# A change to a kernel

A Trainium2 kernel in raw Bass. Each change is traced through the code before it is run; then its result is given, and at the end why.

## The inputs

The reference program's inputs, by name, type and shape:

~~~text
x: float32 [6250, 128]
src: int32 [206250]
dst: int32 [206250]
edge_type_9: int32 [206250]
L0_gnn_W: float32 [128, 128]
L0_gnn_b: float32 [128]
L1_gnn_W_msg: float32 [128, 128]
L1_gnn_b_msg: float32 [128]
L1_gnn_edge_embed: float32 [9, 128]
L1_gnn_W_ih: float32 [384, 128]
L1_gnn_W_hh: float32 [384, 128]
L1_gnn_b_ih: float32 [384]
L1_gnn_b_hh: float32 [384]
~~~

## The kernel

This version passes the check below. Parts that the changes do not touch are left out, as marked.

~~~python
import numpy as np
from contextlib import ExitStack, contextmanager
import concourse.bass as bass
from concourse import mybir
F32, F16, I32, I16 = mybir.dt.float32, mybir.dt.float16, mybir.dt.int32, mybir.dt.int16
ALU = mybir.AluOpType
ACT = mybir.ActivationFunctionType
AX = mybir.AxisListType.X
N, D, E, TYPES = 6250, 128, 206250, 9
LO = 125
BLOCKS = N // LO
EPS = 1e-5
P = slice(0, LO)
CB = 2
CH = CB * LO
CHUNKS = N // CH
WIN = 2
CHWIN = LO
EDGES_MAX = 128
EDGE = 3 * EDGES_MAX
TA, TB = 3, 3
SLOTS = BLOCKS + TB
WCOLS = WIN * SLOTS
BATCH = 25
BATCHES = CHWIN // BATCH
# ... lines 26 to 33 stand in the diff
HPART = HEADS // LO
CAND = HLEN + 64
PAD = 128
NOWHERE = 8191
STEPS = [(0, 2), (2, 5), (5, 10), (10, 15), (15, 20), (20, 25)]
MAXSTEP = 5
MAGIC = 12582912.0
# ... lines 41 to 54 stand in the diff
Gflat_in Gx_in Gxb Gh0 Gdeg Gdeg_root Gconst Gtab_zero Gsum_zero Gemb_out Gh0_scaled Gtable_out Gtable1_out
Ghist Ghot Gerows Gturned0 Gturned1 Gsum_in0 Gsum_in1 Gadded0 Gadded1 Gindex Grows0 Grows1 Gsums
# ... lines 57 to 60 left out
class Chain:
    def __init__(self, eng, sem):
        self.eng, self.sem, self.base, self.k = eng, sem, 0, 0
    def did(self, ins):
        ins.then_inc(self.sem, 1)
        self.k += 1
# ... lines 67 to 72 stand in the diff
        self.base, self.k = before + steps * i, 0
        yield
        assert self.k == steps, (self.k, steps)
        self.base, self.k = before + steps * times, 0
def over_tiles(eng, body, chain=None, steps=0):
# ... lines 78 to 84 left out
def positive(eng, sem, value):
    if not isinstance(value, int) or value > 0:
        eng.wait_ge(sem, value)
def spread(a, shape):
    return a.unsqueeze(2).broadcast_to(shape)
def gnn(nc, x, edges, dst, dst_heads, w0t, b0, wmt, bm, emb, wiht, whht, bih, bhh, out):
    ctx = ExitStack()
    sems = {name: ctx.enter_context(nc.semaphore(name)) for name in SEMAPHORES}
    def sem(name):
        return sems[name]
    def sb(name, shape, dt):
        return ctx.enter_context(nc.sbuf_tensor(name, shape, dt))
    def dram(name, shape, dt):
        return nc.dram_tensor(name, shape, dt).ap()
    with ctx:
# ... lines 100 to 104 left out
        x_sb = sb("x_sb", [128, BLOCKS, D], F32)
        ring = sb("ring", [128, 2, SLOTS * CH], F16)
        adj = [ring[:, k, :].rearrange("p (h n) -> p h n", n=CH) for k in range(2)]
        ring32 = ring[:, :, :].rearrange("p a n -> p (a n)").bitcast(I32)
        TW = BLOCKS * 2 * D
# ... lines 110 to 117 stand in the diff
        raw = sb("raw", [128, RAW, EDGE], I32)
        raw_edge = raw[:, :, :].rearrange("p g (e k) -> p g k e", k=3)
        fields = sb("fields", [128, FRING, 4, EDGES_MAX], F16)
        F_TA, F_SMALL, F_LO, F_COL = range(4)
# ... lines 122 to 124 left out
        iota_w = sb("iota_w", [128, WCOLS], F16)
        iota_lo = sb("iota_lo", [128, 128], F16)
# ... lines 127 to 132 stand in the diff
        thr1 = sb("thr1", [128, CHUNKS], F32)
        heads_i = sb("heads_i", [LO, HPART], I32)
# ... lines 135 to 143 left out
        flags = sb("flags", [128, 4], F32)
        flag_i = sb("flag_i", [1, 1], I32)
        xsum = sb("xsum", [128, BLOCKS], F32)
        xvar = sb("xvar", [128, BLOCKS], F32)
        nmean = sb("nmean", [128, BLOCKS], F32)
        deg = sb("deg", [128, BLOCKS], F32)
        degm = sb("degm", [128, BLOCKS], F32)
        outdeg = sb("outdeg", [128, BLOCKS], F32)
        a0 = sb("a0", [128, BLOCKS], F32)
        c0 = sb("c0", [128, BLOCKS], F32)
# ... lines 154 to 156 left out
        wm_sb = sb("wm_sb", [128, D], F32)
# ... lines 158 to 161 left out
        bg_h = sb("bg_h", [128, 3], F32)
        bg = sb("bg", [128, 2], F32)
# ... lines 164 to 170 stand in the diff
        prs = sb("prs", [128, CB], F32)
        pnm = sb("pnm", [128, CB], F32)
# ... lines 173 to 183 stand in the diff
            a = words[:, at:at + n]
            if len(shape) > 1:
# ... lines 186 to 196 stand in the diff
        msgs, at = carve(words, at, CH)
        nin, at = carve(words, at, CH)
# ... lines 199 to 217 stand in the diff
        out_v = out.rearrange("(p b) f -> p b f", p=LO)
        table_v = table_d.rearrange("(p b) f -> p b f", p=LO)
        XP = 5
        XB = BLOCKS // XP
# ... lines 222 to 228 left out
        rows_in, erows_in, diag, same, lower, sums, before = (cut(k, 128) for k in range(7))
# ... lines 230 to 236 left out
        Gx1s, at = carve(work, 2048, CB, D)
        Gh1s, at = carve(work, at, CB, D)
        Gtbs, at = carve(work, at, CB, D)
        Grz, at = carve(work, at, 2, CH)
        Gaggr, at = carve(work, at, CH)
        Ghst, at = carve(work, at, CH)
        Gmsgs, at = carve(work, at, CH)
        Gnin, at = carve(work, at, CH)
        Gnn, at = carve(work, at, CH)
        Ghnew, at = carve(work, at, CH)
        Gpm2, at = carve(work, at, CB)
        Gzero, at = carve(work, at, 128)
# ... lines 249 to 259 left out
        def blocks(q):
            return slice(CB * q, CB * q + CB)
# ... lines 262 to 269 left out
        def step_of(g):
# ... lines 271 to 276 stand in the diff
            for to, a in ((b0_sb[:, :], b0), (bm_sb[:, :], bm)):
                sp.dma_start(to, a.partition_broadcast(128)).then_inc(sem("weights_in"), 16)
# ... lines 279 to 290 left out
        def sync_build(sp):
            for c in range(CHUNKS):
                if c >= 2:
                    sp.wait_ge(sem("hst"), c - 1)
                    sp.dma_start(h1T_d[c - 2], hst[:, :]).then_inc(sem("h1T_out"), 16)
                sp.wait_ge(sem("evac"), UNITS * (c + 1))
                par = c % 2
# ... lines 298 to 307 left out
                sp.wait_ge(sem("hst"), k + 1)
                sp.dma_start(h1T_d[k], hst[:, :]).then_inc(sem("h1T_out"), 16)
        def sync_h1(sp, m):
            sp.wait_ge(sem("h1T_out"), 16 * CHUNKS)
# ... lines 312 to 335 left out
        def gpsimd_main(gp):
# ... lines 337 to 340 left out
            gp.memset(ident[:, :], 0.0).then_inc(sem("consts0"), 1)
# ... lines 342 to 348 left out
            gp.wait_ge(sem("consts0"), 1)
# ... lines 350 to 355 stand in the diff
                for g in range(*STEPS[m]):
# ... lines 357 to 359 left out
            def run_edges(g):
                gp.wait_ge(sem("run_i"), step_of(g) + 1)
                positive(gp, sem("fields"), g - RAW + 1)
                gp.indirect_dma_start(raw[P, g % RAW, :], None, edges.rearrange("(a n) k -> a (n k)", a=1),
                                      bass.IndirectOffsetOnAxis(run_i[P, g:g + 1], 1)).then_inc(sem(f"runs_in{g % RAW}"), 16)
# ... lines 365 to 375 left out
        def search_scalars(v, ch, m):
            at = slice(*STEPS[m])
            v.wait_ge(sem("counted"), m + 1)
            ch.did(v.tensor_scalar(row[P, at], psCnt[m], -1.0, 0.0, ALU.add, ALU.max))
            ch.wait()
            ch.did(v.tensor_scalar(row[P, at], row[P, at], float(HLEN), None, ALU.mult))
            ch.wait()
            v.tensor_copy(row_i[P, at], row[P, at]).then_inc(sem("rows_i"), 1)
        def search_runs(v, ch, m):
            a, b = STEPS[m]
            at, n = slice(a, b), b - a
            v.wait_ge(sem(f"cand_in{m}"), 16 * n)
            ch.did(v.tensor_tensor(below[P, 0:n, 0:HLEN], cand[P, at, 0:HLEN], spread(thr[P, at], [LO, n, HLEN]),
                                   ALU.is_lt))
            ch.wait()
            ch.did(v.tensor_reduce(cnt[P, at], below[P, 0:n, 0:HLEN], AX, ALU.add))
            ch.wait()
            ch.did(v.tensor_tensor(run0[P, at], row[P, at], cnt[P, at], ALU.add))
            ch.wait()
            v.tensor_scalar(run_i[P, at], run0[P, at], 3.0, None, ALU.mult).then_inc(sem("run_i"), 1)
        def search_odd(v, ch, m):
            a, b = STEPS[m]
            at, n = slice(a, b), b - a
            ch.did(v.tensor_tensor(below[P, 0:n, :], cand[P, at, :], spread(thr1[P, at], [LO, n, CAND]), ALU.is_lt))
# ... lines 400 to 406 stand in the diff
            f_lo, f_col, f_ta, f_small = (fields[P, to, k, :] for k in (F_LO, F_COL, F_TA, F_SMALL))
            for k in range(n):
                v.wait_ge(sem(f"runs_in{(g + k) % RAW}"), 16 * ((g + k) // RAW + 1))
# ... lines 410 to 432 stand in the diff
            ch.did(v.tensor_copy(heads[:, :], heads_i[:, :]))
            v.wait_ge(sem("thresholds"), 1)
            ch.wait()
            def compare(m):
                a, b = STEPS[m]
                positive(v, sem("counted"), m - 1)
# ... lines 439 to 441 left out
                last.then_inc(sem("compared"), 1)
# ... lines 443 to 445 left out
            compare(2)
            search_scalars(v, ch, 1)
# ... lines 448 to 463 stand in the diff
                                   apply_absolute_value=True))
# ... lines 465 to 491 left out
        def scale_rows(v, ch):
# ... lines 493 to 496 left out
            ch.did(v.tensor_tensor(nodes[:, 0, :], run1[P, :], run0[P, 0:CHUNKS], ALU.subtract))
            ch.did(v.tensor_tensor(nodes[:, 1, :], run0[P, 1:CHUNKS + 1], run1[P, :], ALU.subtract))
# ... lines 499 to 505 stand in the diff
            v.wait_ge(sem("g_col"), 1)
            ch.did(v.reciprocal(ginv[:, :], psG))
            v.wait_ge(sem("a_root"), 1)
            ch.did(v.reciprocal(a0[P, :], a0[P, :]))
            ch.wait()
# ... lines 511 to 535 stand in the diff
            ch.did(v.tensor_tensor(
# ... lines 537 to 552 left out
        def post0_x_vector(v, ch, k):
            v.wait_ge(sem("psX"), k + 1)
            v.tensor_tensor(x_sb[P, blocks(k), :], psX, x_sb[P, blocks(k), :], ALU.add).then_inc(sem("x1"), 1)
            v.wait_ge(sem("x1"), k + 1)
            for j in range(CB):
                ch.did(v.bn_stats(pst[P, j, :], x_sb[P, CB * k + j, :]))
            ch.wait()
            for j in range(CB):
                last = v.bn_aggr(pmv[P, j, :], pst[P, j, :])
            last.then_inc(sem("pvar"), 1)
        def post0_norm_vector(v, ch, k):
            v.wait_ge(sem("pstd"), k + 1)
# ... lines 565 to 607 stand in the diff
            if m >= 2:
                v.wait_ge(sem(f"load{slot(m)}_{j}"), 16 * (m // 2))
                v.wait_ge(sem("added"), 4 * (m - 1) + j + 1)
                v.tensor_tensor(into, into, part, ALU.add).then_inc(sem("added"), 1)
            elif m == 1:
                v.wait_ge(sem("added"), j + 1)
                v.tensor_tensor(into, into, part, ALU.add).then_inc(sem("added"), 1)
            else:
                v.tensor_copy(into, part).then_inc(sem("added"), 1)
        def post1_gate_vector(v, ch, m):
            v.wait_ge(sem("psN"), m + 1)
            v.wait_ge(sem("rz"), m + 1)
            positive(v, sem("nn"), m)
            ch.did(v.scalar_tensor_tensor(nin, psN[:, 1, :], bg_h[:, 2:3], rz[:, 0, :], ALU.add, ALU.mult))
            ch.wait()
            v.tensor_tensor(nin, nin, psN[:, 0, :], ALU.add).then_inc(sem("nin"), 1)
        def post1_state_vector(v, ch, m):
            v.wait_ge(sem("nn"), m + 1)
            positive(v, sem("psO"), m)
            ch.did(v.tensor_tensor(hnew, h1c[:, m % 2, :], nn, ALU.subtract))
            ch.wait()
            ch.did(v.tensor_tensor(hnew, rz[:, 1, :], hnew, ALU.mult))
            ch.wait()
            v.tensor_tensor(hnew, nn, hnew, ALU.add).then_inc(sem("hnew"), 1)
        def post1_out_vector(v, m):
            q = chunk(m)
# ... lines 634 to 672 stand in the diff
            positive(act, sem("onehot"), BATCHES * (g - 1))
            for k in range(2):
                act.activation(mch[:, par, k, :, :], spread(psTurn[:, k, :], [128, CHWIN, 2]), ACT.Copy)
            act.activation(mch_s[:, par, 0, :, :], spread(psTurn[:, 2, :], [128, CHWIN, TB]), ACT.Copy)
            for d in range(WIN):
                last = act.activation(mch_s[:, par, 1 + d, :, :], spread(psTurn[:, 3, :], [128, CHWIN, TB]), ACT.Copy)
            last.then_inc(sem("mch"), 1)
        def evacuate(act, c, u):
            act.wait_ge(sem("built"), UNITS * c + u + 1)
# ... lines 682 to 684 left out
            to = lambda k, banks, m: adj[c % 2][:, :, k:k + banks * m].rearrange("p h (b x) -> p h b x", b=banks)
            if n >= UNIT:
                x = WIN * BANKW
                act.activation(to(x * 2 * u, 2, x), ps[:, s:s + 2, 0:x * SLOTS].rearrange("p b (x h) -> p h b x", h=SLOTS),
                               ACT.Copy).then_inc(sem("evac"), 1)
            else:
                for b in range(2):
                    x = WIN * (BANKW if b == 0 else n - BANKW)
                    last = act.activation(to(WIN * (UNIT * u + BANKW * b), 1, x),
                                          ps[:, s + b:s + b + 1, 0:x * SLOTS].rearrange("p b (x h) -> p h b x", h=SLOTS),
# ... lines 695 to 702 stand in the diff
                last.then_inc(sem("h0"), 1)
        def post0_aggr_scalar(act, k):
            act.wait_ge(sem("used0"), k + 1)
            positive(act, sem("psX"), k)
            act.activation(by_block(aggr[:, :]), by_node(psD[k % 2]), ACT.Relu, scale=1.0 / HSCALE)\
               .then_inc(sem("aggr"), 1)
        def post0_std_scalar(act, k):
            act.wait_ge(sem("pvar"), k + 1)
            act.activation(prs[P, :], pmv[P, :, 1], ACT.Sqrt, bias=epst[P, :]).then_inc(sem("pstd"), 1)
        def post0_h1_scalar(act, k):
            act.wait_ge(sem("pnm"), k + 1)
            positive(act, sem("psT"), k)
            for j in range(CB):
                last = act.activation(h1s[P, j, :], x_sb[P, CB * k + j, :], ACT.Relu, bias=pnm[P, j:j + 1],
                                      scale=prs[P, j:j + 1])
            last.then_inc(sem("h1"), 1)
        def post0_hst_scalar(act, k):
            act.wait_ge(sem("psT"), k + 1)
# ... lines 721 to 784 stand in the diff
            act.activation(by_block(msgs), by_node(psD[(CHUNKS + m) % 2]), ACT.Copy, scale=ginv[:, 0:1])\
               .then_inc(sem("msg"), 1)
        def post1_gate_scalar(act, m):
            act.wait_ge(sem("psRZ"), m + 1)
            positive(act, sem("hnew"), m)
            for a in range(2):
                last = act.activation(rz[:, a, :], psRZ[:, a, :], ACT.Sigmoid, bias=bg[:, a:a + 1])
            last.then_inc(sem("rz"), 1)
# ... lines 793 to 817 stand in the diff
            pe.wait_ge(sem("fields"), g + 1)
            positive(pe, sem("mch"), g)
            for k, f in enumerate((F_LO, F_COL, F_TA, F_SMALL)):
                last = pe.matmul(psTurn[:, k, :], fields[P, g % FRING, f, :], identh[P, P], start=True, stop=True)
            last.then_inc(sem("turned"), 1)
        def build_window(pe, c, w):
            b, k = divmod(w, BATCH)
            u, i = divmod(w, UNIT)
            if k == 0:
# ... lines 827 to 833 stand in the diff
                last.then_inc(sem("built"), 1)
            elif k == BATCH - 1:
                last.then_inc(sem("spent"), 1)
        def product0(pe, c, first, last):
            for i in range(first, last):
# ... lines 839 to 841 left out
                if i == 2 * BLOCKS - 1:
                    mm.then_inc(sem("used0"), 1)
        def post0_x_tensor(pe, k):
            pe.wait_ge(sem("aggr"), k + 1)
            positive(pe, sem("tab_lo"), k)
            for j in range(CB):
                last = pe.matmul(psX[:, j, :], aggr[:, LO * j:LO * (j + 1)], w0_sb[:, :], start=True, stop=True)
            last.then_inc(sem("psX"), 1)
        def post0_turn_tensor(pe, k):
            pe.wait_ge(sem("h1"), k + 1)
            for j in range(CB):
                last = pe.transpose(psT[:, LO * j:LO * (j + 1)], h1s[P, j, :], ident[P, P])
            last.then_inc(sem("psT"), 1)
# ... lines 855 to 869 stand in the diff
                        if t == 0:
                            pe.wait_ge(sem("evac"), UNITS)
                        pe.wait_ge(sem("tab0"), 2 * t + 2)
                        product0(pe, 0, 2 * TBATCH * t, 2 * TBATCH * (t + 1))
                    if c >= 2 and w >= 12:
# ... lines 875 to 881 stand in the diff
                        POST0[w](pe, c - 2)
# ... lines 883 to 885 left out
                if c == 1:
                    pe.wait_ge(sem("tab0"), 2 * (BLOCKS // TBATCH))
# ... lines 888 to 895 stand in the diff
        def post1_gates_tensor(pe, m):
# ... lines 897 to 909 left out
        def post1_turn_tensor(pe, m):
            pe.wait_ge(sem("hnew"), m + 1)
            positive(pe, sem("result"), m)
# ... lines 913 to 918 stand in the diff
            pe.wait_ge(sem("tab_lo"), CHUNKS - 1)
            for m in range(CHUNKS):
# ... lines 921 to 923 left out
                else:
                    pe.wait_ge(sem("aggr"), CHUNKS - 1)
                for j, (a, b) in enumerate(PARTS):
                    if m >= 2:
                        pe.wait_ge(sem(f"load{slot(m)}_{j}"), 16 * (m // 2))
                    for h in range(a, b):
                        K = 128 if h < TB else LO
                        if m == 0 and h == CB * (CHUNKS - 1):
                            pe.wait_ge(sem("tab_lo"), CHUNKS)
                        for s in range(2):
                            last = pe.matmul(psD[bank], tabv[1][0:K, h, s, :], adj[slot(m)][0:K, h, :],
# ... lines 935 to 942 stand in the diff
                        post1_turn_tensor(pe, m - 1)
# ... lines 944 to 947 left out
        def general_sync(sp):
            sp.dma_start(flat_e[P, :], edges[0:E, :].rearrange("(p n) k -> p (n k)", p=LO)).then_inc(sem("Gflat_in"), 16)
            sp.dma_start(x_sb[P, :, :], x_v).then_inc(sem("Gx_in"), 16)
# ... lines 951 to 974 left out
        def general_scalar(act):
# ... lines 976 to 983 left out
            for n in range(CHUNKS):
# ... lines 985 to 991 left out
                for j in range(CB):
                    last = act.activation(Gh1s[P, j, :], Gx1s[P, j, :], ACT.Relu, bias=pnm[P, j:j + 1],
                                          scale=prs[P, j:j + 1])
# ... lines 995 to 1151 left out
        def general_tensor(pe):
# ... lines 1153 to 1160 left out
            pe.matmul(GpsHist, zero[P, 0:LO], zero[P, 0:BLOCKS], start=False, stop=True,
                      skip_group_check=True).then_inc(sem("Ghist"), 1)
# ... lines 1163 to 1228 left out
        def _(sp):
# ... lines 1230 to 1234 left out
        def _(act):
# ... lines 1236 to 1239 left out
        def _(gp):
            gpsimd_main(gp)
            branch(gp, general_gpsimd)
# ... lines 1243 to 1250 stand in the diff
        def _(pe):
# ... lines 1252 to 1276 left out
~~~

## The check

Each version is built for the chip and then run in the instruction-level simulator with its race detector on. The run must end, and the outputs must be finite and agree with the reference within bounds. A version can fail by a data race, a semaphore race, a deadlock, NaN or inf, wrong values, a read of memory that it has not written, or a refusal by the build. The simulator fills memory that was never written with NaN and refuses most reads of bytes that still belong to an earlier tile.

## Change 1, to the kernel above

~~~diff
--- before.py
+++ after.py
@@ -26,8 +26,9 @@
 BANKW = 4
 UNIT = 2 * BANKW
 UNITS = (CHWIN + UNIT - 1) // UNIT
+HOTS = 3
 AHEAD = 3
-RAW = 9
+RAW = 6
 FRING = 6
 PARTE = E // LO
 HEADS, HLEN = 1250, 165
@@ -41,14 +42,15 @@
 HSCALE = 4096.0
 PARTS = [(0, 13), (13, 26), (26, 38), (38, BLOCKS)]
 TBATCH = 10
-HALF = 6250
+ON_ACT = 2
+JUNK = 6
 SEMAPHORES = """
 heads_in weights_in emb_rows_in dst_in x_in0 x_in1 x_in2 x_in3 x_in4 ends_set ends_in
 thresholds consts consts0 compared counted rows_i cand_in0 cand_in1 cand_in2 cand_in3 cand_in4 cand_in5 run_i
-runs_in0 runs_in1 runs_in2 runs_in3 runs_in4 runs_in5 runs_in6 runs_in7 runs_in8
+runs_in0 runs_in1 runs_in2 runs_in3 runs_in4 runs_in5
 squares sq_sum wm_norm scaled g_col emb_in sums0 mean0 var0 a_square a_root scale0 h0 tab0 x_b
 fields turned mch onehot built spent evac adj_out0 adj_out1 types_moved
-used0 aggr psX x1 pvar pstd pnm h1 psT hst psM tab_hi tab_lo h1T_out
+used0 aggr psX x1 pvar pstd pnm h1 psT hst psM tab_hi psF tab_lo h1T_out
 used1 added h1c_in0 h1c_in1 msg psRZ psN rz nin nn hnew psO result out
 load0_0 load0_1 load0_2 load0_3 load1_0 load1_1 load1_2 load1_3
 mismatch flag_sum flag_set v_chain
@@ -67,6 +69,8 @@
         return ins
     def wait(self, but=0):
         self.eng.wait_ge(self.sem, self.base + self.k - but)
+    def wait_to(self, k):
+        self.eng.wait_ge(self.sem, self.base + k)
     @contextmanager
     def loop(self, i, times, steps):
         before = self.base + self.k
@@ -110,8 +114,8 @@
         tabs = [sb(f"tab{k}", [128, TW], F16) for k in range(2)]
         tabv = [t[:, :].rearrange("p (h s f) -> p h s f", s=2, f=D) for t in tabs]
         HOT = 128 + WCOLS
-        work = sb("work", [128, HALF], F32)
-        hot = work[:, 0:BATCH * HOT].bitcast(F16).rearrange("p (s k n) -> p s k n", s=2, k=BATCH)
+        work = sb("work", [128, HOTS * BATCH * HOT // 2], F32)
+        hot = work[:, :].bitcast(F16).rearrange("p (s k n) -> p s k n", s=HOTS, k=BATCH)
         lohot = hot[:, :, :, 0:128]
         combo = hot[:, :, :, 128:HOT]
         typehot = hot[:, :, :, LO - BLOCKS:HOT].rearrange("p s k (m h) -> p s k m h", h=SLOTS)[:, :, :, :, BLOCKS:SLOTS]
@@ -127,6 +131,7 @@
         iota_t = sb("iota_t", [128, 1 + WIN, TB], F16)
         ident = sb("ident", [128, 128], F32)
         identh = sb("identh", [128, 128], F16)
+        nidenth = sb("nidenth", [128, 128], F16)
         ones = sb("ones", [128, 128], F32)
         onesh = sb("onesh", [128, 1], F16)
         thr = sb("thr", [128, CHUNKS], F32)
@@ -164,7 +169,6 @@
         gsc = sb("gsc", [128, D], F32)
         ginv = sb("ginv", [128, 1], F32)
         embs = sb("embs", [TYPES, D], F32)
-        embf = sb("embf", [TYPES, D], F32)
         embh = sb("embh", [TYPES, 2, D], F16)
         pst = sb("pst", [128, CB, 6], F32)
         pmv = sb("pmv", [128, CB, 2], F32)
@@ -173,11 +177,11 @@
         h1s = sb("h1s", [128, CB, D], F32)
         aggr = sb("aggr", [128, CH], F32)
         hst = sb("hst", [128, CH], F32)
+        junk = sb("junk", [128, JUNK, D], F16)
         SW = MAXSTEP * CHWIN
-        compared = ring[:, 0, 0:2 * HPART * SW].rearrange("p (s j n) -> p s j n", s=2, j=HPART)
+        compared = tabs[1][:, 0:2 * HPART * SW].rearrange("p (s j n) -> p s j n", s=2, j=HPART)
         second = ring32[:, SLOTS * CH // 2:SLOTS * CH]
         cand = second[:, 0:CHUNKS * CAND].rearrange("p (g n) -> p g n", g=CHUNKS)
-        thr16 = work[:, 0:(CHUNKS * CHWIN + 1) // 2].bitcast(I16)[:, 0:CHUNKS * CHWIN]
         early = tabs[0][:, :].bitcast(F32)
         def carve(words, at, *shape):
             n = int(np.prod(shape))
@@ -186,11 +190,18 @@
                 a = a.rearrange("p (a b) -> p a b", a=shape[0])
             return a, at + n
         raw_dst, at = carve(early.bitcast(I32), 0, PARTE + 1)
-        unsorted, at = carve(early, at, PARTE)
-        below, at = carve(early, at, MAXSTEP, CAND)
+        unsorted = early[:, at:at + PARTE // 2].bitcast(F16)
+        at += PARTE // 2
+        below = early[:, at:at + (MAXSTEP * CAND + 1) // 2].bitcast(F16)[:, 0:MAXSTEP * CAND]\
+            .rearrange("p (g n) -> p g n", g=MAXSTEP)
+        at += (MAXSTEP * CAND + 1) // 2
+        thr16 = early[:, at:at + (CHUNKS * CHWIN + 1) // 2].bitcast(I16)[:, 0:CHUNKS * CHWIN]
+        at += (CHUNKS * CHWIN + 1) // 2
         emb_sb, at = carve(early, at, TYPES, D)
         sq, at = carve(early, at, D)
         gtmp, at = carve(early, at, D)
+        embf, at = carve(early, at, D)
+        embf = embf[0:TYPES, :]
         h0 = tabs[1][:, :].bitcast(F32).rearrange("p (b f) -> p b f", f=D)
         words = raw[:, :, :].rearrange("p g n -> p (g n)").bitcast(F32)
         rz, at = carve(words, 0, 2, CH)
@@ -199,19 +210,20 @@
         nn, at = carve(words, at, CH)
         hnew, at = carve(words, at, CH)
         h1c, at = carve(words, at, 2, CH)
-        counted_n = work[:, :].bitcast(F16)
+        counted_n = work[:, 0:BLOCKS * CH // 2].bitcast(F16)
         counted_v = counted_n.rearrange("p (h n) -> p h n", n=CH)
         ps = ctx.enter_context(nc.psum_tensor("ps", [128, 8, 512], F32))
         psD = [ps[:, 4 + k, 0:CH] for k in range(2)]
         psX = ps[P, 6, 0:CB * D].rearrange("p (b f) -> p b f", f=D)
         psT = ps[:, 6, 0:CH]
-        psM = ps[P, 6, 256:256 + CB * D].rearrange("p (b f) -> p b f", f=D)
+        psM2 = ps[P, 6, 256:256 + CB * D]
+        psM = psM2.rearrange("p (b f) -> p b f", f=D)
         psRZ = ps[:, 0, :].rearrange("p (a n) -> p a n", a=2)[:, :, 0:CH]
         psN = ps[:, 1, :].rearrange("p (a n) -> p a n", a=2)[:, :, 0:CH]
         psO = ps[P, 2, 0:CB * D].rearrange("p (b f) -> p b f", f=D)
         psB = ps[:, 6, 0:128]
         psG = ps[:, 5, 0:1]
-        psCnt = [ps[P, m, 0:b - a] for m, (a, b) in enumerate(STEPS)]
+        psCnt = [ps[P, 4 + m % 2, 8 * m:8 * m + b - a] for m, (a, b) in enumerate(STEPS)]
         psTurn = ps[:, 7, 0:4 * CHWIN].rearrange("p (k w) -> p k w", k=4)
         psFlag = ps[0:1, 7, 508:509]
         x_v = x.rearrange("(p b) f -> p b f", p=LO)
@@ -271,6 +283,7 @@
             return next(m for m, (a, b) in enumerate(STEPS) if a <= g < b)
         def sync_prepare(sp):
             sp.dma_start(heads_i[:, :], dst_heads).then_inc(sem("heads_in"), 16)
+            sp.wait_ge(sem("cand_in0"), 16 * (STEPS[0][1] - STEPS[0][0]))
             for to, a in ((w0_sb, w0t), (wm_sb, wmt), (wih_sb, wiht), (whh_sb, whht), (bg_i, bih), (bg_h, bhh),
                           (embs, emb)):
                 sp.dma_start(to[:, :], a).then_inc(sem("weights_in"), 16)
@@ -350,6 +363,7 @@
             gp.affine_select(out=ident[:, :], in_=ident[:, :], compare_op=ALU.not_equal, fill=1.0, base=0,
                              pattern=[[-1, 128]], channel_multiplier=1).then_inc(sem("consts0"), 1)
             gp.wait_ge(sem("consts0"), 2)
+            gp.tensor_scalar(nidenth[:, :], ident[:, :], -1.0, None, ALU.mult)
             gp.tensor_copy(identh[:, :], ident[:, :]).then_inc(sem("consts"), 1)
             def candidates(m):
                 gp.wait_ge(sem("rows_i"), m + 1)
@@ -400,7 +414,7 @@
             ch.wait()
             ch.did(v.tensor_reduce(cnt1[P, at], below[P, 0:n, :], AX, ALU.add))
             ch.wait()
-        def unpack(v, ch, g, n):
+        def unpack_steps(v, ch, g, n):
             at, to = slice(g % RAW, g % RAW + n), slice(g % FRING, g % FRING + n)
             t_q, t_d, t_t, t_a = (temps[P, k, 0:n * EDGES_MAX].rearrange("p (g e) -> p g e", g=n) for k in range(4))
             e_src, e_dst, e_typ = (raw_edge[P, at, k, :] for k in range(3))
@@ -410,23 +424,33 @@
             ch.did(v.tensor_scalar(t_q, e_src, 1.0 / BLOCKS, 0.5 / BLOCKS - 0.5, ALU.mult, ALU.add))
             ch.did(v.tensor_tensor(t_d, e_dst, spread(thr[P, g:g + n], [LO, n, EDGES_MAX]), ALU.subtract))
             ch.did(v.tensor_scalar(t_t, e_typ, 0.0, float(TYPES - 1), ALU.max, ALU.min))
-            ch.wait()
+            done = ch.k
+            yield
+            ch.wait_to(done)
             positive(v, sem("turned"), g + n - FRING)
             ch.did(v.tensor_scalar(f_lo, t_q, MAGIC, MAGIC, ALU.add, ALU.subtract))
             ch.did(v.tensor_scalar(t_d, t_d, -1.0, float(WIN), ALU.max, ALU.min))
             ch.did(v.tensor_scalar(t_a, t_t, float(TB), None, ALU.is_ge))
-            ch.wait()
+            done = ch.k
+            yield
+            ch.wait_to(done)
             ch.did(v.scalar_tensor_tensor(t_q, f_lo, -float(BLOCKS), e_src, ALU.mult, ALU.add))
             ch.did(v.scalar_tensor_tensor(f_ta, t_t, float(2 * TB), t_a, ALU.is_ge, ALU.add))
             ch.did(v.tensor_scalar(over[P, g:g + n].unsqueeze(2), t_d[:, :, EDGES_MAX - 1:EDGES_MAX], float(WIN), None,
                                    ALU.is_lt))
-            ch.wait()
+            done = ch.k
+            yield
+            ch.wait_to(done)
             ch.did(v.scalar_tensor_tensor(f_col, t_d, float(SLOTS), t_q, ALU.mult, ALU.add))
             ch.did(v.scalar_tensor_tensor(t_t, f_ta, -float(TB), t_t, ALU.mult, ALU.add))
-            ch.wait()
-            ch.did(v.scalar_tensor_tensor(f_small, t_d, float(TB), t_t, ALU.mult, ALU.add))
-            ch.wait()
-            v.sem_inc(sem("fields"), n)
+            done = ch.k
+            yield
+            ch.wait_to(done)
+            v.scalar_tensor_tensor(f_small, t_d, float(TB), t_t, ALU.mult, ALU.add).then_inc(sem("fields"), n)
+            yield
+        def unpack(v, ch, g, n):
+            for _ in unpack_steps(v, ch, g, n):
+                pass
         def vector_prepare(v, ch):
             v.memset(epst[:, :], EPS)
             v.wait_ge(sem("heads_in"), 16)
@@ -448,16 +472,22 @@
             v.wait_ge(sem("consts"), 1)
             search_runs(v, ch, 0)
             compare(3)
+            unpack(v, ch, 0, 1)
+            search_runs(v, ch, 1)
             search_scalars(v, ch, 2)
-            search_runs(v, ch, 1)
+            return compare
+        def search_on(v, ch, compare):
             compare(4)
             search_scalars(v, ch, 3)
-            unpack(v, ch, 0, 1)
+            search_runs(v, ch, 2)
+            unpack(v, ch, 1, 2)
             compare(5)
-            search_scalars(v, ch, 4)
             v.wait_ge(sem("weights_in"), 144)
             v.tensor_tensor(sq[:, :], wm_sb[:, :], wm_sb[:, :], ALU.mult).then_inc(sem("squares"), 1)
+            search_scalars(v, ch, 4)
+            search_runs(v, ch, 3)
             search_scalars(v, ch, 5)
+            search_runs(v, ch, 4)
         def scale_weights(v, ch):
             v.wait_ge(sem("emb_rows_in"), 16)
             ch.did(v.tensor_reduce(gtmp[:, :], emb_sb.rearrange("p t f -> p f t"), AX, ALU.max,
@@ -499,7 +529,7 @@
             ch.did(v.tensor_reduce(flags[P, 3:4], cnt1[P, :], AX, ALU.max))
             ch.wait()
             ch.did(v.tensor_scalar(degm[P, :], deg[P, :], 1.0, None, ALU.max))
-            v.wait_ge(sem("var0"), 1)
+            v.wait_ge(sem("var0"), BLOCKS)
             ch.did(v.tensor_scalar(a0[P, :], xvar[P, :], 1.0 / D, EPS, ALU.mult, ALU.add))
             ch.wait()
             v.tensor_tensor(a0[P, :], a0[P, :], degm[P, :], ALU.mult).then_inc(sem("a_square"), 1)
@@ -511,25 +541,31 @@
             ch.did(v.tensor_scalar(a0[P, :], a0[P, :], HSCALE, None, ALU.mult))
             ch.wait()
             v.tensor_tensor(c0[P, :], nmean[P, :], a0[P, :], ALU.mult).then_inc(sem("scale0"), 1)
+        def rows_vector(v, t):
+            for b in range(TBATCH * t, TBATCH * (t + 1)):
+                last = v.tensor_scalar(h0[P, b, :], x_sb[P, b, :], a0[P, b:b + 1], c0[P, b:b + 1], ALU.mult, ALU.add)
+            last.then_inc(sem("h0"), 1)
         def split_rows(v, t):
             at = slice(TBATCH * t, TBATCH * t + TBATCH)
             v.wait_ge(sem("h0"), t + 1)
-            v.tensor_copy(tabv[0][P, at, 0, :], h0[P, at, :]).then_inc(sem("tab0"), 1)
+            v.tensor_scalar(tabv[0][P, at, 0, :], h0[P, at, :], 0.0, None, ALU.max).then_inc(sem("tab0"), 1)
             v.wait_ge(sem("tab0"), 2 * t + 1)
-            v.tensor_tensor(tabv[0][P, at, 1, :], h0[P, at, :], tabv[0][P, at, 0, :], ALU.subtract).then_inc(sem("tab0"), 1)
+            v.scalar_tensor_tensor(tabv[0][P, at, 1, :], h0[P, at, :], 0.0, tabv[0][P, at, 0, :], ALU.max,
+                                   ALU.subtract).then_inc(sem("tab0"), 1)
         def add_bias(v, ch, t):
             at = slice(TBATCH * t, TBATCH * t + TBATCH)
             v.wait_ge(sem("h0"), t + 1)
             ch.did(v.tensor_tensor(x_sb[P, at, :], x_sb[P, at, :],
                                    b0_sb[P, :].unsqueeze(1).broadcast_to([LO, TBATCH, D]), ALU.add))
         def onehots(v, ch, c, b):
-            par, s = c % 2, (c + b) % 2
+            par, s = c % 2, (BATCHES * c + b) % HOTS
             if b == 0:
                 v.wait_ge(sem("mch"), c + 1)
-            if b == 1:
-                positive(v, sem("built"), UNITS * c)
+            before, k = divmod(BATCHES * c + b - HOTS, BATCHES)
+            if k == BATCHES - 1:
+                positive(v, sem("built"), UNITS * (before + 1))
             else:
-                positive(v, sem("spent"), (BATCHES - 1) * c + max(b - 1, 0))
+                positive(v, sem("spent"), (BATCHES - 1) * before + k + 1)
             at = slice(BATCH * b, BATCH * (b + 1))
             lo2, col2 = (mch[:, par, k, at, :] for k in range(2))
             even = LO + 1
@@ -565,43 +601,43 @@
             ch.did(v.reciprocal(prs[P, :], prs[P, :]))
             ch.wait()
             v.scalar_tensor_tensor(pnm[P, :], pmv[P, :, 0], -1.0, prs[P, :], ALU.mult, ALU.mult).then_inc(sem("pnm"), 1)
-        def post0_table_vector(v, k):
-            v.wait_ge(sem("tab_hi"), k + 1)
-            v.tensor_tensor(tabv[1][P, blocks(k), 1, :], psM, tabv[1][P, blocks(k), 0, :], ALU.subtract)\
-             .then_inc(sem("tab_lo"), 1)
-        def vector_build(v, ch):
+        def vector_build(v, ch, compare):
             for c in range(CHUNKS):
-                if c == 1:
+                steps = iter(())
+                if c % AHEAD == 1 and c + 2 < CHUNKS:
+                    steps = unpack_steps(v, ch, c + 2, min(AHEAD, CHUNKS - c - 2))
+                for b in range(BATCHES):
+                    onehots(v, ch, c, b)
+                    next(steps, None)
+                    if c == 0 and b == 2:
+                        search_on(v, ch, compare)
+                    if c == 1:
+                        if b == 0:
+                            rows_vector(v, 2)
+                        if b >= 1:
+                            split_rows(v, b - 1)
+                        if b == 3:
+                            rows_vector(v, 3)
+                    if c >= 2 and b == 1:
+                        post0_x_vector(v, ch, c - 2)
+                    if c >= 2 and b == 3:
+                        post0_norm_vector(v, ch, c - 2)
+                next(steps, None)
+                if c == 0:
                     check_sorted(v, ch)
-                    for m in range(2, len(STEPS)):
-                        search_runs(v, ch, m)
+                    search_runs(v, ch, 5)
                     scale_weights(v, ch)
                     for m in range(len(STEPS)):
                         search_odd(v, ch, m)
                     scale_rows(v, ch)
-                if c % AHEAD == AHEAD - 1 and c + 1 < CHUNKS:
-                    unpack(v, ch, c + 1, min(AHEAD, CHUNKS - c - 1))
-                for b in range(BATCHES):
-                    onehots(v, ch, c, b)
-                    if c == 0 and b == 1:
-                        unpack(v, ch, 1, 2)
-                    if c == 1 and b >= 1:
-                        split_rows(v, b - 1)
-                    if c >= 3 and b == 0:
-                        post0_table_vector(v, c - 3)
-                    if c >= 2 and b == 1:
-                        post0_x_vector(v, ch, c - 2)
-                    if c >= 2 and b == 2:
-                        post0_norm_vector(v, ch, c - 2)
                 if c == 1:
+                    rows_vector(v, 4)
                     split_rows(v, 4)
                     for t in range(BLOCKS // TBATCH):
                         add_bias(v, ch, t)
                     ch.wait()
-            post0_table_vector(v, CHUNKS - 3)
             post0_x_vector(v, ch, CHUNKS - 2)
             post0_norm_vector(v, ch, CHUNKS - 2)
-            post0_table_vector(v, CHUNKS - 2)
         def add_counts(v, m, j):
             a, b = (CH * k for k in PARTS[j])
             part, into = ring[P, slot(m), a:b], counted_n[P, a:b]
@@ -634,39 +670,46 @@
             v.wait_ge(sem("psO"), m + 1)
             v.tensor_tensor(x_sb[P, blocks(q), :], psO, x_sb[P, blocks(q), :], ALU.add).then_inc(sem("result"), 1)
         def vector_layer1(v, ch):
+            last = CHUNKS - 1
             v.wait_ge(sem("built"), UNITS * CHUNKS)
             for m in range(CHUNKS):
                 if m == 0:
                     add_counts(v, m, 0)
-                    post0_x_vector(v, ch, CHUNKS - 1)
-                    post0_norm_vector(v, ch, CHUNKS - 1)
+                    post0_x_vector(v, ch, last)
+                    post0_norm_vector(v, ch, last)
+                    for j in range(1, 4):
+                        add_counts(v, m, j)
+                    continue
+                if m < last:
+                    add_counts(v, m, 0)
                     add_counts(v, m, 1)
-                    post0_table_vector(v, CHUNKS - 1)
-                    add_counts(v, m, 2)
-                    add_counts(v, m, 3)
-                    continue
-                add_counts(v, m, 0)
-                add_counts(v, m, 1)
                 post1_gate_vector(v, ch, m - 1)
                 add_counts(v, m, 2)
                 post1_state_vector(v, ch, m - 1)
                 add_counts(v, m, 3)
                 post1_out_vector(v, m - 1)
+                if m == last - 1:
+                    add_counts(v, last, 0)
+                    add_counts(v, last, 1)
             v.wait_ge(sem("added"), 4 * CHUNKS)
-            ch.did(v.tensor_reduce(outdeg[P, :], counted_v[P, :, :], AX, ALU.add))
+            for to, other in ((124, 126), (62, 64), (32, 32)):
+                ch.did(v.tensor_tensor(counted_v[P, :, 0:to], counted_v[P, :, 0:to], counted_v[P, :, other:other + to],
+                                       ALU.add))
+                ch.wait()
+            ch.did(v.tensor_reduce(outdeg[P, :], counted_v[P, :, 0:32], AX, ALU.add))
             ch.did(v.tensor_reduce(flags[P, 0:1], over[P, :], AX, ALU.max))
+            ch.did(v.tensor_scalar(flags[P, 3:4], flags[P, 3:4], float(CAND), None, ALU.is_ge))
             ch.wait()
             ch.did(v.tensor_tensor(outdeg[P, :], outdeg[P, :], deg[P, :], ALU.not_equal))
-            ch.did(v.tensor_scalar(flags[P, 3:4], flags[P, 3:4], float(CAND), None, ALU.is_ge))
             ch.wait()
             ch.did(v.tensor_reduce(flags[P, 2:3], outdeg[P, :], AX, ALU.max))
             ch.wait()
             v.tensor_reduce(over[P, 0:1], flags[P, :], AX, ALU.add).then_inc(sem("mismatch"), 1)
-            post1_gate_vector(v, ch, CHUNKS - 1)
+            post1_gate_vector(v, ch, last)
             v.wait_ge(sem("flag_sum"), 1)
             v.tensor_scalar(flag_i[:, :], psFlag, 0.0, None, ALU.is_gt).then_inc(sem("flag_set"), 1)
-            post1_state_vector(v, ch, CHUNKS - 1)
-            post1_out_vector(v, CHUNKS - 1)
+            post1_state_vector(v, ch, last)
+            post1_out_vector(v, last)
         def turn_scalar(act, g):
             par = g % 2
             act.wait_ge(sem("turned"), g + 1)
@@ -695,8 +738,9 @@
                                           ACT.Copy)
                 last.then_inc(sem("evac"), 1)
         def square(act, b):
-            return act.activation(h0[P, b, :], x_sb[P, b, :], ACT.Square, bias=nmean[P, b:b + 1],
-                                  accum_out=xvar[P, b:b + 1])
+            positive(act, sem("var0"), b - JUNK + 1)
+            act.activation(junk[P, b % JUNK, :], x_sb[P, b, :], ACT.Square, bias=nmean[P, b:b + 1],
+                           accum_out=xvar[P, b:b + 1]).then_inc(sem("var0"), 1)
         def scaled_row(act, b):
             last = act.activation(h0[P, b, :], x_sb[P, b, :], ACT.Relu, bias=c0[P, b:b + 1], scale=a0[P, b:b + 1])
             if b % TBATCH == TBATCH - 1:
@@ -721,64 +765,73 @@
             positive(act, sem("psM"), k)
             positive(act, sem("h1T_out"), 16 * k)
             act.activation(hst[:, :], psT, ACT.Copy).then_inc(sem("hst"), 1)
-        def post0_table_scalar(act, k):
+        def post0_high_scalar(act, k):
             act.wait_ge(sem("psM"), k + 1)
             if k == 0:
                 act.wait_ge(sem("tab0"), 2 * (BLOCKS // TBATCH))
             act.activation(tabv[1][P, blocks(k), 0, :], psM, ACT.Copy).then_inc(sem("tab_hi"), 1)
+        def post0_low_scalar(act, k):
+            act.wait_ge(sem("psF"), k + 1)
+            act.activation(tabv[1][P, blocks(k), 1, :], psM, ACT.Copy).then_inc(sem("tab_lo"), 1)
+        def post0_scalar(act, k):
+            post0_aggr_scalar(act, k)
+            post0_std_scalar(act, k)
+            post0_h1_scalar(act, k)
+            post0_hst_scalar(act, k)
+            post0_high_scalar(act, k)
+            post0_low_scalar(act, k)
+        def row_sums(act, k):
+            act.wait_ge(sem(f"x_in{k}"), 32)
+            for b in range(k * XB, (k + 1) * XB):
+                positive(act, sem("sums0"), b - JUNK + 1)
+                act.activation(junk[P, b % JUNK, :], x_sb[P, b, :], ACT.Copy, accum_out=xsum[P, b:b + 1])\
+                   .then_inc(sem("sums0"), 1)
         def scalar_main(act):
+            act.wait_ge(sem("cand_in0"), 16 * (STEPS[0][1] - STEPS[0][0]))
             for k in range(XP):
                 for rows in (slice(0, 112), slice(112, LO)):
                     act.dma_start(x_sb[rows, k * XB:(k + 1) * XB, :], x_v[rows, k * XB:(k + 1) * XB, :])\
                        .then_inc(sem(f"x_in{k}"), 16)
-            for k in range(XP):
-                act.wait_ge(sem(f"x_in{k}"), 32)
-                for b in range(k * XB, (k + 1) * XB):
-                    last = act.activation(h0[P, b, :], x_sb[P, b, :], ACT.Copy, accum_out=xsum[P, b:b + 1])
-            last.then_inc(sem("sums0"), 1)
-            act.wait_ge(sem("sums0"), 1)
-            act.activation(nmean[P, :], xsum[P, :], ACT.Copy, scale=-1.0 / D).then_inc(sem("mean0"), 1)
-            act.wait_ge(sem("mean0"), 1)
-            done = 0
+            turn_scalar(act, 0)
+            row_sums(act, 0)
             for c in range(CHUNKS):
-                if c == 0:
-                    turn_scalar(act, 0)
                 if c == 1:
                     act.wait_ge(sem("a_square"), 1)
                     act.activation(a0[P, :], a0[P, :], ACT.Sqrt).then_inc(sem("a_root"), 1)
                     act.wait_ge(sem("scale0"), 1)
-                    for b in range(TBATCH):
+                    for b in range(ON_ACT * TBATCH):
                         scaled_row(act, b)
                 if c >= 2:
                     post0_aggr_scalar(act, c - 2)
                 for u in range(UNITS):
                     evacuate(act, c, u)
-                    if u == (2 if c else 10) and c + 1 < CHUNKS:
+                    if u == (2 if c else 9) and c + 1 < CHUNKS:
                         turn_scalar(act, c + 1)
                     if c == 0:
-                        for b in range(4 * u, min(4 * u + 4, BLOCKS)):
-                            last = square(act, b)
-                        if u == 13:
-                            last.then_inc(sem("var0"), 1)
+                        if 1 <= u <= 4:
+                            row_sums(act, u)
+                        if u == 5:
+                            act.wait_ge(sem("sums0"), BLOCKS)
+                            act.activation(nmean[P, :], xsum[P, :], ACT.Copy, scale=-1.0 / D).then_inc(sem("mean0"), 1)
+                            act.wait_ge(sem("mean0"), 1)
+                        if 6 <= u:
+                            for b in range(5 * (u - 6), 5 * (u - 5)):
+                                square(act, b)
+                        if u == 15:
                             act.wait_ge(sem("sq_sum"), 1)
                             act.activation(gsc[:, :], psB, ACT.Sqrt).then_inc(sem("wm_norm"), 1)
-                    if c == 1:
-                        for b in range(TBATCH + 3 * u, min(TBATCH + 3 * u + 3, BLOCKS)):
-                            scaled_row(act, b)
                     if c >= 2:
-                        if u == 5:
+                        if u == 4:
                             post0_std_scalar(act, c - 2)
-                        if u == 8:
+                        if u == 7:
                             post0_h1_scalar(act, c - 2)
+                        if u == 9:
+                            post0_hst_scalar(act, c - 2)
                         if u == 11:
-                            post0_hst_scalar(act, c - 2)
+                            post0_high_scalar(act, c - 2)
                         if u == 14:
-                            post0_table_scalar(act, c - 2)
-            post0_aggr_scalar(act, CHUNKS - 2)
-            post0_std_scalar(act, CHUNKS - 2)
-            post0_h1_scalar(act, CHUNKS - 2)
-            post0_hst_scalar(act, CHUNKS - 2)
-            post0_table_scalar(act, CHUNKS - 2)
+                            post0_low_scalar(act, c - 2)
+            post0_scalar(act, CHUNKS - 2)
         def post1_message_scalar(act, m):
             act.wait_ge(sem("used1"), 4 * m + 4)
             positive(act, sem("psN"), m)
@@ -793,25 +846,28 @@
             act.wait_ge(sem("nin"), m + 1)
             act.activation(nn, nin, ACT.Tanh, bias=bg_i[:, 2:3]).then_inc(sem("nn"), 1)
         def scalar_layer1(act):
-            post0_aggr_scalar(act, CHUNKS - 1)
-            post0_std_scalar(act, CHUNKS - 1)
-            post0_h1_scalar(act, CHUNKS - 1)
-            post0_hst_scalar(act, CHUNKS - 1)
-            post0_table_scalar(act, CHUNKS - 1)
+            post0_scalar(act, CHUNKS - 1)
             for m in range(CHUNKS):
                 post1_message_scalar(act, m)
                 post1_gate_scalar(act, m)
         def tensor_prepare(pe):
             pe.wait_ge(sem("consts"), 1)
-            for m, (a, b) in enumerate(STEPS):
-                if m == len(STEPS) - 1:
-                    turn_tensor(pe, 0)
-                pe.wait_ge(sem("compared"), m + 1)
-                for g in range(b - a):
-                    for j in range(HPART):
-                        last = pe.matmul(psCnt[m][:, g:g + 1], compared[P, m % 2, j, CHWIN * g:CHWIN * (g + 1)],
-                                         onesh[P, :], start=j == 0, stop=j == HPART - 1)
-                last.then_inc(sem("counted"), 1)
+            for m in range(3):
+                count(pe, m)
+            turn_tensor(pe, 0)
+            count(pe, 3)
+        def count(pe, m):
+            a, b = STEPS[m]
+            pe.wait_ge(sem("compared"), m + 1)
+            for g in range(b - a):
+                for j in range(HPART):
+                    last = pe.matmul(psCnt[m][:, g:g + 1], compared[P, m % 2, j, CHWIN * g:CHWIN * (g + 1)],
+                                     onesh[P, :], start=j == 0, stop=j == HPART - 1)
+            last.then_inc(sem("counted"), 1)
+        def count_on(pe):
+            count(pe, 4)
+            turn_tensor(pe, 1)
+            count(pe, 5)
             pe.wait_ge(sem("squares"), 1)
             pe.matmul(psB, ones[:, :], sq[:, :], start=True, stop=True).then_inc(sem("sq_sum"), 1)
         def turn_tensor(pe, g):
@@ -827,7 +883,7 @@
                 pe.wait_ge(sem("onehot"), BATCHES * c + b + 1)
             if i == 0:
                 positive(pe, sem("evac"), UNITS * c + u - 1)
-            s, o = (c + b) % 2, WCOLS * (i % BANKW)
+            s, o = (BATCHES * c + b) % HOTS, WCOLS * (i % BANKW)
             last = pe.matmul(ps[:, 2 * (u % 2) + i // BANKW, o:o + WCOLS], lohot[:, s, k, :], combo[:, s, k, :],
                              start=True, stop=True)
             if i == UNIT - 1 or w == CHWIN - 1:
@@ -855,15 +911,23 @@
         def post0_table_tensor(pe, k):
             pe.wait_ge(sem("hst"), k + 1)
             for j in range(CB):
-                last = pe.matmul(psM[:, j, :], hst[:, LO * j:LO * (j + 1)], wm_sb[:, :], start=True, stop=True)
+                last = pe.matmul(psM[:, j, :], hst[:, LO * j:LO * (j + 1)], wm_sb[:, :], start=j == 0, stop=False,
+                                 skip_group_check=True)
             last.then_inc(sem("psM"), 1)
-        POST0 = {18: post0_x_tensor, 75: post0_turn_tensor, 95: post0_table_tensor}
+        def post0_low_tensor(pe, k):
+            pe.wait_ge(sem("tab_hi"), k + 1)
+            pe.matmul(psM, nidenth[P, P], tabv[1][P, blocks(k), 0, :], start=False, stop=True,
+                      skip_group_check=True).then_inc(sem("psF"), 1)
+        POST0 = {14: post0_x_tensor, 72: post0_turn_tensor, 88: post0_table_tensor, 104: post0_low_tensor}
+        SENT = [0, 14, 38, 60, 80, 100]
         def tensor_build(pe):
             for c in range(CHUNKS):
                 sent = 0
                 for w in range(CHWIN):
                     build_window(pe, c, w)
-                    if w == (UNIT if c else 9 * UNIT) and c + 1 < CHUNKS:
+                    if c == 0 and w == 3 * BATCH - 1:
+                        count_on(pe)
+                    if c and w == UNIT and c + 1 < CHUNKS:
                         turn_tensor(pe, c + 1)
                     if c == 1 and w % BATCH == BATCH - 1 and w >= 2 * BATCH - 1:
                         t = w // BATCH - 1
@@ -875,7 +939,9 @@
                         if w == 12:
                             pe.wait_ge(sem("evac"), UNITS * c)
                             positive(pe, sem("aggr"), c - 2)
-                        to = 2 * BLOCKS * (w - 11) // (CHWIN - 12)
+                        b, k = divmod(w, BATCH)
+                        to = (SENT[1] * (k - 11) // (BATCH - 12) if b == 0 else
+                              SENT[b] + (SENT[b + 1] - SENT[b]) * (k + 1) // BATCH)
                         product0(pe, c - 1, sent, to)
                         sent = to
                     if c >= 2 and w in POST0:
@@ -888,8 +954,8 @@
                     product0(pe, 0, 2 * BLOCKS - 2 * TBATCH, 2 * BLOCKS)
             pe.wait_ge(sem("evac"), UNITS * CHUNKS)
             pe.wait_ge(sem("aggr"), CHUNKS - 2)
-            steps = (post0_x_tensor, post0_turn_tensor, post0_table_tensor)
-            for a, b, post in zip((0, 16, 50, 70), (16, 50, 70, 100), steps + (None,)):
+            steps = (post0_x_tensor, post0_turn_tensor, post0_table_tensor, post0_low_tensor)
+            for a, b, post in zip((0, 16, 50, 60, 70), (16, 50, 60, 70, 100), steps + (None,)):
                 product0(pe, CHUNKS - 1, a, b)
                 if post:
                     post(pe, CHUNKS - 2)
@@ -913,6 +979,7 @@
             for j in range(CB):
                 last = pe.transpose(psO[:, j, :], hnew[:, LO * j:LO * (j + 1)], ident[:, :])
             last.then_inc(sem("psO"), 1)
+        LAST0 = {8: post0_x_tensor, 26: post0_turn_tensor, 31: post0_table_tensor, 36: post0_low_tensor}
         def tensor_layer1(pe):
             pe.wait_ge(sem("emb_in"), 16 * TA)
             pe.wait_ge(sem("types_moved"), 32)
@@ -935,8 +1002,8 @@
                                              start=h == 0 and s == 0, stop=h == BLOCKS - 1 and s == 1)
                         if h == b - 1:
                             last.then_inc(sem("used1"), 1)
-                        if m == 0 and h in (8, 24, 34):
-                            {8: post0_x_tensor, 24: post0_turn_tensor, 34: post0_table_tensor}[h](pe, CHUNKS - 1)
+                        if m == 0 and h in LAST0:
+                            LAST0[h](pe, CHUNKS - 1)
                     if m and j == 1:
                         post1_gates_tensor(pe, m - 1)
                     if m and j == 3:
@@ -1243,8 +1310,8 @@
         @block.vector
         def _(v):
             ch = Chain(v, sem("v_chain"))
-            vector_prepare(v, ch)
-            vector_build(v, ch)
+            compare = vector_prepare(v, ch)
+            vector_build(v, ch, compare)
             vector_layer1(v, ch)
             branch(v, general_vector)
         @block.tensor
~~~

### Trace

1. The hunks, in diff order.
- Constants: `HOTS = 3`, `RAW` 9 to 6, `ON_ACT`, `JUNK`; semaphores `runs_in6..8` go, `psF` comes.
- `Chain.wait_to`. `work` grows to HOTS slots; new `nidenth`, `junk`; `embf` and `thr16` move into `early` (tabs[0]), `compared` into tabs[1].
- `unsorted` and `below` become F16; `counted_n` is sliced; `psCnt` goes to banks 4 and 5.
- DMAs wait on `cand_in0`. `unpack` becomes a generator. The searches are split into `vector_prepare` and `search_on`.
- `var0` counts to BLOCKS. `rows_vector` is added on the vector engine; `split_rows` applies the max. `onehots` uses three slots.
- The low table half moves to PE and ScalarE (`psF`). `vector_build`, `vector_layer1`, `scalar_main`, `tensor_prepare`, `count_on`, `SENT` and `LAST0` are reordered.

2. Does the carved memory fit? SLOTS = 53, WCOLS = 106, HOT = 234. `work` has 3·25·234/2 = 8775 words, and `counted_n` takes 6250. `early`: 1651 + 825 + 573 + 1563 + 1152 + 128 + 128 + 128 = 6148 of 6400 words. `compared`: 2·10·625 = 12500 of 12800 halves. The printed carves from `raw` sum to 2000 words (rz 500, four of 250, h1c 500) of 6·384 = 2304. Net SBUF growth is 10100 + 1536 + 256 − 4608 − 512 = 6772 bytes; several declarations are left out, so the total cannot be formed.

3. Do moved buffers overlap live data? `compared` shares tabs[1] with `h0`. `h0` is now written only in c = 1, after `scale0`; the vector reaches that after `search_scalars(5)` waits for `counted` 6, PE's last read of `compared`. `below`, `thr16`, `sq` and `embf` are used before `split_rows(0)` in c = 1. `cand` lies in ring[1], first evacuated in c = 1, behind one-hots that follow `search_odd`. These close.

4. Are the three one-hot slots freed properly? For c = 0, b = 3: divmod(0, 5) = (0, 0), wait `spent` ≥ 1. For c = 1, b = 0: (0, 2), `spent` ≥ 3. For c = 1, b = 2: (0, 4), `built` ≥ 16. PE increments `spent` at w = 24, 49, 74, 99 and `built` at 124, so the thresholds fit. PE's slot `(BATCHES * c + b) % HOTS` matches the vector's.

5. Can `psCnt` collide in a bank? Steps 0, 2, 4 share bank 4. `count(4)` waits `compared` 5, from `compare(4)`, which the vector issues after `search_scalars(2)` has read its columns. `count(5)` follows `compare(5)`, after `search_scalars(3)`; `count(3)` follows `compare(3)`, after `search_scalars(1)`. For `count(2)` the place of `search_scalars(0)` is in left-out lines.

6. Is the open group in psM sound? The first fp32 matmul starts with j = 0 and clears the bank's bits, so j = 1 without start overwrites columns 384 to 511, as the Trainium skill's PSUM page states for clear bits. `post0_low_tensor` then adds −hi after `tab_hi`. Between w = 88 and w = 104 no other matmul starts in bank 6; the next psX waits `tab_lo`. `nidenth` is written by GpSimd before the `identh` copy carrying `consts`, and each core executes in order. The operands are fp16 in SBUF, and shapes are 125 by 256.

7. Does the split order hang? PE's `count_on` stands after w = 74, needing one-hot batches 0 to 2; the vector calls `search_on` after exactly those. `turn_tensor(1)` needs `fields` 2, given by `unpack(1, 2)` before `compare(5)`. ACT's `turn_scalar(1)` at u = 9 needs w = 79 built, past `count_on`. `unpack(0, 1)` now precedes `search_scalars(2)`, and RAW = 6 makes `run_edges(9)` wait for `fields` ≥ 4. The GpSimd order of candidates and runs (lines 365 to 375) is left out, so that cycle can be neither shown nor excluded.

8. Does the generator keep its data? For c = 1, g = 3, n = 3 the raw and field slots are 3 to 5. Five resumes reach the step that adds 3 to `fields`, and a sixth resume ends it. For c = 4, g = 6 the slots are 0 to 2 with `turned` ≥ 3. Each stage after the first waits through `wait_to(done)`. This holds.

9. Who increments `h0` now? ACT runs `for b in range(ON_ACT * TBATCH): scaled_row(act, b)`, giving +1 after block 9 and +1 after block 19. The vector's `rows_vector` ends in `last.then_inc(sem("h0"), 1)`, giving +1 each for t = 2, 3 and 4. Two engines feed a counter whose reader still says `v.wait_ge(sem("h0"), t + 1)`.

By hand in c = 1: at b = 0 the vector runs `onehots(1, 0)` and `rows_vector(v, 2)`, so `h0` can be 1 with nothing from ACT. At b = 1 `split_rows(v, 0)` waits for `h0` ≥ 1 and reads `h0[P, 0:10, :]`, which ACT writes. Its own increment for blocks 20 to 29 meets that wait. At b = 2 `split_rows(v, 1)` waits for 2: one from the vector and one from ACT suffice, while blocks 10 to 19 may be unfinished. At b = 3 the threshold 3 means all three increments, so that one is safe; 4 and 5 are safe too.

10. Does another wait order ACT's rows before these reads? `onehots(1, 1)` waits `spent` ≥ 4, and `onehots(1, 2)` waits `built` ≥ 16; both concern chunk 0. PE's last chunk 0 unit waits `evac` ≥ 14, and ACT issues those evacuations before `act.wait_ge(sem("scale0"), 1)` and its scaled rows. `mch` ≥ 2 comes from `turn_scalar(act, 1)`, also in chunk 0. Nothing after `scale0` on ACT reaches the vector except `h0`. ACT may well be ahead in time, since 25 one-hot windows lie between, but no wait holds it. The ambiguity stands whatever the timing.

11. Remaining places, briefly. `rows_vector` reads `c0`, whose write carries `scale0`, on which the vector never waits; intervening vector instructions lie between, and part of `onehots` is left out, so this is a lesser doubt. `junk` reuse waits `b - JUNK + 1` on its own counters. The outdeg fold covers all columns: 124 + 126, then 62 from 64, then 32 from 32, leaving 0 to 31.

12. Weighing: the `h0` counter is the printed fault, met in c = 1 at `split_rows(v, 0)`. The wait can be met by either engine's increment, so a semaphore race is the likely report; the unordered read of tabs[1] behind it is the same fault seen as a data race. A hang through the unseen GpSimd order ranks second. The forecast is failure by a semaphore race.

Verdict before the run: it fails with a semaphore race (chance of passing: 9 in 100).

### Result

The version failed with a data race.

~~~text
RaceCondition: Single-core race (core 0)
READ(tab1) without proper synchronization with prior op WRITE(tab1) which is Activation instruction #141, but this READ is only synchronized with Activation instructions through #140.
Prior Instruction I-1107 : ACT Activation wait:S[scale0]>=1 out=[dt.float32@tab1_set:[[6400, 125], [1, 128]]] in=[dt.float32@x_sb_set:[[6400, 125], [1, 128]], dt.float32@c0_set:[[50, 125], [1, 1]], dt.float32@a0_set:[[50, 125], [1, 1]], 0] func=ActivationFunctionType.Relu 
Current Instruction I-4096 : DVE TensorScalarPtr wait:S[h0]>=1 out=[dt.float16@tab0_set:[[12800, 125], [256, 10], [1, 128]]] in=[dt.float32@tab1_set:[[6400, 125], [1, 1280]], 0] op0=AluOpType.max reverse0=False op1=AluOpType.bypass reverse1=False apply_transpose=False is_tensor_scalar_addr=False is_scalar_tensor_tensor=False is_tensor_tensor_scan=False negate_second_output=False  update:S[tab0]++1
~~~

## Trying a fix

Step 9 names it: I-4096 is the `tab1` read in `split_rows(v, 0)`, whose `h0` >= 1 the increment of `rows_vector(v, 2)` can meet before ACT's rows, I-1107 among them, are done. Each engine needs its own counter, also in `add_bias`.

~~~diff
--- before.py
+++ after.py
@@ -49,5 +49,5 @@
 thresholds consts consts0 compared counted rows_i cand_in0 cand_in1 cand_in2 cand_in3 cand_in4 cand_in5 run_i
 runs_in0 runs_in1 runs_in2 runs_in3 runs_in4 runs_in5
-squares sq_sum wm_norm scaled g_col emb_in sums0 mean0 var0 a_square a_root scale0 h0 tab0 x_b
+squares sq_sum wm_norm scaled g_col emb_in sums0 mean0 var0 a_square a_root scale0 h0 h0_vec tab0 x_b
 fields turned mch onehot built spent evac adj_out0 adj_out1 types_moved
 used0 aggr psX x1 pvar pstd pnm h1 psT hst psM tab_hi psF tab_lo h1T_out
@@ -545,8 +545,13 @@
             for b in range(TBATCH * t, TBATCH * (t + 1)):
                 last = v.tensor_scalar(h0[P, b, :], x_sb[P, b, :], a0[P, b:b + 1], c0[P, b:b + 1], ALU.mult, ALU.add)
-            last.then_inc(sem("h0"), 1)
+            last.then_inc(sem("h0_vec"), 1)
+        def wait_rows(v, t):
+            if t < ON_ACT:
+                v.wait_ge(sem("h0"), t + 1)
+            else:
+                v.wait_ge(sem("h0_vec"), t - ON_ACT + 1)
         def split_rows(v, t):
             at = slice(TBATCH * t, TBATCH * t + TBATCH)
-            v.wait_ge(sem("h0"), t + 1)
+            wait_rows(v, t)
             v.tensor_scalar(tabv[0][P, at, 0, :], h0[P, at, :], 0.0, None, ALU.max).then_inc(sem("tab0"), 1)
             v.wait_ge(sem("tab0"), 2 * t + 1)
@@ -555,5 +560,5 @@
         def add_bias(v, ch, t):
             at = slice(TBATCH * t, TBATCH * t + TBATCH)
-            v.wait_ge(sem("h0"), t + 1)
+            wait_rows(v, t)
             ch.did(v.tensor_tensor(x_sb[P, at, :], x_sb[P, at, :],
                                    b0_sb[P, :].unsqueeze(1).broadcast_to([LO, TBATCH, D]), ALU.add))
~~~

ACT alone brings `h0` to 1 and 2, for blocks 0 to 19; the vector alone brings `h0_vec` to 1, 2 and 3, each before its `split_rows`. No wait exceeds its count, and the list of semaphores stays shorter than before change 1. The run stopped in c = 1, so the open psM group and the layer 1 order remain untested; they carry most of the risk. Chance of passing: 77 in 100.

The patched version passed the check.

The pass bears out the counter as the fault, though the patched version was not run on a chip. The patch cures it: vector rows leave `h0` for `h0_vec`, and no overlap or part of the change is given up. The wait in `add_bias` was not itself at fault: `split_rows(v, 4)` had already waited for all five increments of `h0`. It had to change because `h0` now stops at 2, so its waits for 3, 4 and 5 would never be met. `rows_vector` still reads `c0` with no wait of its own on `scale0`, the lesser doubt of step 11.

## Why change 1 failed

The deciding rule: a threshold orders a read after a producer only if the count cannot reach it while the producer's increment for that data is still missing. For `split_rows(v, 0)` the vector's increment alone reaches 1; for `split_rows(v, 1)` it reaches 2 together with ACT's first. Before the change ACT alone incremented `h0`, in the order of its blocks, so `t + 1` always counted the rows about to be read.

A chip could be harmed too: the Trainium skill's overview says engines run in parallel and synchronize only through semaphores, so the vector could read rows not yet written.

The trace in hindsight. Step 9 holds and decides the case; step 12 went wrong in the kind of failure. It chose "a semaphore race is the likely report" and treated the data race as a second view. Step 9's arithmetic already gave an unordered access on those rows, which this run reported as a data race.

Step 10 also overreaches with "Nothing after `scale0` on ACT reaches the vector except `h0`". At b = 3, `onehots` waits `spent` ≥ 5; PE's window 24 there waits `evac` ≥ 18, and ACT issues those evacuations after its scaled rows. For b = 1 and 2, where the race lies, the claim holds.

The patched version keeps the `c0` read of step 11 and the queue order of step 7. Its run ended, so the waits of step 7 close no cycle in that run. That the `c0` read was not reported settles nothing about a chip.

To carry over. When part of a producer's work moves to a second engine that increments the same semaphore, check for each threshold whether the new increments, alone or with some of the old ones, can meet it while an increment it is meant to count is missing. A new increment that is ordered after the wait, or after the increments that the wait is meant to count, does no harm. Otherwise name the exact read left unordered and weigh it as a data race as well as a semaphore race.
